# A change to a kernel

A Trainium2 kernel in raw Bass. Each change is traced through the code before it is run; then its result is given, and at the end why.

## The inputs

From the reference program:

~~~python
kernel_name = 'mk_perceiver_d1_seqx_r2_e72c59'
~~~

The reference program's inputs, by name, type and shape:

~~~text
x: float32 [8, 64, 512]
ctx_1024: float32 [8, 1601, 512]
L0_xattn_Wq1: float32 [16, 512, 32]
L0_xattn_Wk1: float32 [16, 512, 32]
L0_xattn_Wv1: float32 [16, 512, 32]
L0_xattn_bv1: float32 [16, 32]
L0_xattn_Wq2: float32 [16, 512, 32]
L0_xattn_Wk2: float32 [16, 512, 32]
L0_xattn_Wv2: float32 [16, 512, 32]
L0_xattn_bv2: float32 [16, 32]
L0_xattn_g1: float32 [512]
L0_xattn_be1: float32 [512]
L0_xattn_g2: float32 [512]
L0_xattn_be2: float32 [512]
L0_xattn_g3: float32 [512]
L0_xattn_be3: float32 [512]
L0_xattn_Wf1: float32 [512, 2048]
L0_xattn_bf1: float32 [2048]
L0_xattn_Wf2: float32 [2048, 512]
L0_xattn_bf2: float32 [512]
L0_attn_Wq: float32 [512, 512]
L0_attn_Wk: float32 [512, 512]
L0_attn_Wv: float32 [512, 512]
L0_attn_conv_q: float32 [512, 4]
L0_attn_conv_k: float32 [512, 4]
L0_attn_conv_v: float32 [512, 4]
L0_attn_Wb: float32 [512, 4]
L0_attn_Wdec: float32 [512, 4]
L0_attn_Wmix: float32 [512, 4]
L0_attn_conv_mix: float32 [4, 4]
L0_attn_mix_bias: float32 [4]
L0_attn_rms_w: float32 [128]
L0_attn_Wo: float32 [512, 512]
L0_ffn_Wg: float32 [512, 8]
L0_ffn_bg: float32 [8]
L0_ffn_W1: float32 [8, 512, 2048]
L0_ffn_W2: float32 [8, 512, 2048]
L0_ffn_W3: float32 [8, 2048, 512]
~~~

## The kernel

This version passes the check below. Parts that the changes do not touch are left out, as marked.

~~~python
from contextlib import ExitStack
import numpy as np
import concourse.bass as bass
import concourse.mybir as mybir
F32 = mybir.dt.float32
F32R = mybir.dt.float32r
U32 = mybir.dt.uint32
ALU = mybir.AluOpType
ACT = mybir.ActivationFunctionType
AX = mybir.AxisListType
P = 128
B, S, D = 8, 64, 512
TOK = B * S
NT = TOK // P
NC = D // P
H, E = 16, 32
NP = H // 2
SCALE = float(E) ** -0.5
CTX = 1601
CW = CTX + 1
G = 256
EPS = 1e-5
MASKED = -3.0e38
HID = 2048
NH = HID // P
GH = 4
NEXP = 8
CAP = int(TOK / NEXP * 1.25)
TAPS = 4
def build(nc, a, out):
    ctx = ExitStack()
    sems = {}
    def sem(name):
        if name not in sems:
            sems[name] = ctx.enter_context(nc.semaphore(name))
        return sems[name]
    base = 2176
    def at(name, offset, shape, dt=F32):
        return nc.alloc_sbuf_tensor_at(name, shape, dt, offset=base + offset)
    sc = ctx.enter_context(nc.psum_tensor("sc", [P, 4, 512], F32))
# ... lines 41 to 43 left out
    bank = [sc[:, 0, :], sc[:, 1, :], sc[:, 2, :], sc[:, 3, :], ring[0][:, :], ring[1][:, :], turnbank[:, :], pv[:, :]]
    ident = at("ident", 0, [P, P])
# ... lines 46 to 50 left out
    nmax = at("nmax", 1536, [P, 2, NP])
    esum = at("esum", 1600, [P, 2, NP])
    rinv = at("rinv", 1664, [P, 2, NP])
    cat = at("cat", 2048, [P, D])
    xa = at("xa", 4096, [P, NT, D])
    R = 12288
    qT = at("qT", R, [P, NC, TOK])
    prob = at("prob", R + 8192, [P, 4, 512])
    wk_h = at("wk_h", R + 16384, [P, NC, D], F32R)
    wk_l = at("wk_l", R + 24576, [P, NC, D], F32R)
    wv_h = at("wv_h", R + 32768, [P, NC, D], F32R)
    wv_l = at("wv_l", R + 40960, [P, NC, D], F32R)
# ... lines 63 to 71 left out
    bv2 = at("bv2", R + 208960, [P, D])
    mix = at("mix", R + 211008, [P, D])
    nm = at("nm", R + 213056, [P, 2, 2, H])
    psum = at("psum", R + 213312, [P, 2, 2, H])
    corr = at("corr", R + 213568, [P, 2, H])
# ... lines 77 to 100 stand in the diff
        return a[name].rearrange("(c p) n -> p c n", p=P)
    def row_dram(name):
        return a[name].partition_broadcast(P)
    block = ctx.enter_context(nc.Block())
    class Chain:
        def __init__(self, eng, name):
            self.eng, self.sem, self.n = eng, sem(name), 0
        def __call__(self, instruction):
            self.n += 1
            instruction.then_inc(self.sem, 1)
            self.eng.wait_ge(self.sem, self.n)
    def over_tiles(v, n=NT):
        return v.unsqueeze(1).to_broadcast([v.shape[0], n, v.shape[1]])
    def over_width(v, w):
        return v.unsqueeze(2).to_broadcast([v.shape[0], v.shape[1], w])
# ... lines 116 to 124 left out
    def norm_apply(dve, n, dst, src, t):
        dve.wait_ge(sem("rstd_ready"), norm_count(n, t))
        return dve.tensor_scalar(dst[:, t, :], src[:, t, :], mv[:, t, 0:1], rstd[:, t:t + 1], ALU.subtract, ALU.mult)
    def norm_center(dve, src, t, gain):
        return dve.scalar_tensor_tensor(src[:, t, :], src[:, t, :], mv[:, t, 0:1], gain, ALU.subtract, ALU.mult)
    def norm_shift(dve, n, dst, src, t, shift):
        dve.wait_ge(sem("rstd_ready"), norm_count(n, t))
        return dve.scalar_tensor_tensor(dst[:, t, :], src[:, t, :], rstd[:, t:t + 1], shift, ALU.mult, ALU.add)
    def norm_affine(dve, link, n, dst, src, t, gain, shift):
        dve.wait_ge(sem("variance_ready"), norm_count(n, t))
        link(norm_center(dve, src, t, gain))
        return norm_shift(dve, n, dst, src, t, shift)
    def sp_self(sp):
# ... lines 138 to 148 stand in the diff
                           pattern=[[-1, P]], channel_multiplier=1).then_inc(sem("ident_ready"), 1)
# ... lines 150 to 165 stand in the diff
        for t in range(NT):
            norm_apply(dve, 0, xa, xin, t).then_inc(sem("normed"), 1)
# ... lines 168 to 289 stand in the diff
            pe.wait_ge(sem("normed"), t + 1)
            for c in range(NC):
                m = pe.transpose(bank[c][:, t * P:(t + 1) * P], xa[:, t, c * P:(c + 1) * P], ident[:, :])
        m.then_inc(sem("turned"), 1)
        pe.wait_ge(sem("turned_copied"), 4)
        for i, b0 in enumerate((0, 4)):
            pe.wait_ge(sem(f"matrix{i}_loaded"), 16)
            for j in range(NC):
# ... lines 298 to 359 stand in the diff
    WIDTHS = (W0, W1)
    FIRST = (0, 512 - W1)
    TILES = (((0, P), (P, P), (2 * P, P)), ((0, P), (P, P), (2 * P, P), (3 * P, W1 - W0)))
    GROUPS = ((0, W0), (W0, W0), (2 * W0, W0), (3 * W0 - 1, W1 + 1))
    NR = 8 * B
# ... lines 365 to 373 left out
    LOADS, JOBS, SEGMENTS = [], [], []
# ... lines 375 to 390 left out
    segment(B - 1, (0, 1), 0, ALL, range(8 * B - 16, 8 * B - 8))
    segment(B - 1, (2,), 1, FAR, range(8 * B - 8, 8 * B - 5))
    segment(B - 1, (3,), 1, NEAR, range(8 * B - 5, 8 * B - 3))
    NX, NJ = len(LOADS), len(JOBS)
    LAST_JOB = [max(k for k in range(NJ) if JOBS[k][1] == x) for x in range(NX)]
    PLAN = [[[] for _ in range(4)] for _ in range(NR)]
    def slots_of(n):
        return 3 if n % 2 else 4
    for first_, last_, rounds_ in SEGMENTS[1:]:
        slots = [(n, s) for n in rounds_ for s in range(slots_of(n))]
# ... lines 401 to 406 stand in the diff
    def value_job(b, c, r):
        return max(k for k in range(NJ) if JOBS[k][0] == "v" and JOBS[k][2] == b
                   and VTILES[JOBS[k][3]][0] == r and JOBS[k][4] in (None, c // 2))
    OWNERS = (("v", "v", "a"), ("v", "a", "v", "a"))
    TURNS = [(n, k) for n in range(NR) for k in range(len(OWNERS[n % 2]))]
# ... lines 412 to 421 left out
    def heads(n):
        c = n % 8 // 2
        return slice(4 * c, 4 * c + 4)
    def score_columns(r):
        return slice(FIRST[r], FIRST[r] + WIDTHS[r])
    X_B = [16 * t + 19 for t in range(NT - 1)]
    def sp_cross(sp):
# ... lines 429 to 435 stand in the diff
                         a["ctxT"][b, :, t0:t0 + w].rearrange("(c p) t -> p c t", p=P)).then_inc(sem(f"ctx_loaded{x % 3}"), 16)
            if x == 4:
                sp.wait_ge(sem("outputs_done"), B)
                for i, name in enumerate(("g2", "be2")):
                    sp.dma_start(rows2[:, i, :], row_dram(name)).then_inc(sem("rows2_loaded"), 16)
    def act_split(act, x):
        w = GROUPS[LOADS[x][1]][1]
        act.wait_ge(sem(f"ctx_loaded{x % 3}"), 16 * (x // 3 + 1))
        if x >= 2:
            act.wait_ge(sem("job_done"), LAST_JOB[x - 2] + 1)
        act.copy(x_h[x % 2][:, :, 0:w], raw[x % 3][:, :, 0:w]).then_inc(sem("ctx_high"), 1)
    def pool_split(pool, x):
        w = GROUPS[LOADS[x][1]][1]
        pool.wait_ge(sem("ctx_high"), x + 1)
# ... lines 450 to 456 stand in the diff
                for k in PLAN[n][s]:
                    if k in LAST_JOB and JOBS[k][1] + 2 < NX:
                        pool_split(pool, JOBS[k][1] + 2)
            if n in X_B:
# ... lines 461 to 465 left out
    def pe_project(pe, k):
        job = JOBS[k]
        x = job[1]
        t0, w = GROUPS[LOADS[x][1]]
        if k >= 2:
            pe.wait_ge(sem("job_copied_v" if k % 2 else "job_copied_a"), k // 2)
        pe.wait_ge(sem("ctx_low"), x + 1)
        if job[0] == "k":
            e = job[3] * P
            for c in range(NC):
                for n, (wt, xt) in enumerate(((wk_h, x_h[x % 2]), (wk_h, x_l[x % 3]), (wk_l, x_h[x % 2]))):
                    m = pe.matmul(ring[k % 2][:, 0:w], wt[:, c, e:e + P], xt[:, c, 0:w],
                                  start=c == 0 and n == 0, stop=c == NC - 1 and n == 2)
        else:
            i, half = job[3], job[4]
            r, j, t = VTILES[i]
            cols = slice(0, D) if half is None else slice(half * G, half * G + G)
            t1 = BASES[r][j] + TILES[r][t][0] - t0
            rows = tile_width(i)
            for c in range(NC):
                for n, (xt, wt) in enumerate(((x_h[x % 2], wv_h), (x_h[x % 2], wv_l), (x_l[x % 3], wv_h))):
                    m = pe.matmul(ring[k % 2][0:rows, 0:cols.stop - cols.start], xt[:, c, t1:t1 + rows], wt[:, c, cols],
                                  start=c == 0 and n == 0, stop=c == NC - 1 and n == 2)
        m.then_inc(sem("job_done"), 1)
    def pe_scores(pe, n):
        b, c, r = n // 8, n % 8 // 2, n % 2
        pe_copied(pe, key_job(b, c, r))
        if n == 0:
            pe.wait_ge(sem("pad_masked"), 1)
            pe.wait_ge(sem("qT_ready"), NC)
        else:
            pe.wait_ge(sem("prob_ready"), 4 * n)
        for j in (0, 1):
            w = W0 if j else WIDTHS[r]
            for i in range(4):
                rows = slice(E * i, E * i + E)
# ... lines 502 to 518 left out
    def pe_outputs(pe, n):
# ... lines 520 to 526 left out
        for j in (0, 1):
            count = len(tiles) - r * j
            for t in range(count):
                i = tile_index(r, j, t)
                rows = tile_width(i)
                for h in range(4):
                    q = (2 * r + j) * S
                    m = pe.matmul(pv[E * h:E * h + E, q:q + S], v[b % 2][0:rows, i, (4 * c + h) * E:(4 * c + h + 1) * E],
                                  pT[0:rows, h * len(tiles) + t, j * S:j * S + S], start=t == 0, stop=t == count - 1)
        m.then_inc(sem("outputs_done"), 1)
    def pe_fold(pe, g):
        pe.wait_ge(sem("outputs_copied"), g + 1)
        for r in (0, 1):
            for j in (0, 1):
                m = pe.matmul(pv[S * j:S * j + S, 2 * P + r * P:3 * P + r * P], part[:, g % 2, (2 * r + j) * S:(2 * r + j + 1) * S],
# ... lines 542 to 551 stand in the diff
            for k in range(max(LAST_JOB[0] + 2, LAST_JOB[x - 1] + 1), LAST_JOB[x] + 1):
                pe_project(pe, k)
            if x >= 2:
                pe_turn_probs(pe, 0, x - 2)
# ... lines 556 to 577 left out
    def job_views(k):
# ... lines 579 to 584 left out
        i, half = job[3], job[4]
        cols = slice(0, D) if half is None else slice(half * G, half * G + G)
        rows = tile_width(i)
        return v[b % 2][0:rows, i, cols], ring[k % 2][0:rows, 0:cols.stop - cols.start]
    def turned_views(n, k):
        rows = block_rows(n)
        return pT[0:rows, 4 * k:4 * k + 4, :].rearrange("p t w -> p (t w)"), turnbank[0:rows, :]
    def act_jobs(act, jobs):
        for k in jobs:
            if k % 2 == 0:
                act.wait_ge(sem("job_done"), k + 1)
                dst, src = job_views(k)
                act.copy(dst, src).then_inc(sem("job_copied_a"), 1)
            if k in LAST_JOB and JOBS[k][1] + 2 < NX:
                act_split(act, JOBS[k][1] + 2)
    def act_turned(act, n, k):
        if turn_owner(n, k) == "a":
            act.wait_ge(sem("tiles_turned"), turn_index(n, k) + 1)
            dst, src = turned_views(n, k)
            act.copy(dst, src).then_inc(sem("turned_a"), 1)
    def act_exp(act, n, i):
# ... lines 606 to 611 left out
        act.activation(prob[:, i, 0:WIDTHS[r]], sc[:, i, score_columns(r)], ACT.Exp, bias=nm[:, b % 2, r, h:h + 1],
                       accum_out=psum[:, b % 2, r, h:h + 1]).then_inc(sem("prob_ready"), 1)
    def act_correction(act, g):
        b, c = g // 4, g % 4
        act.wait_ge(sem("shift_ready"), g + 1)
        act.activation(corr[:, b % 2, 4 * c:4 * c + 4], shift[:, b % 2, 4 * c:4 * c + 4], ACT.Exp)\
           .then_inc(sem("corr_ready"), 1)
    def act_part(act, g):
        act.wait_ge(sem("outputs_done"), B + 2 * g + 2)
        act.copy(part[:, g % 2, :], pv[:, 0:2 * P]).then_inc(sem("outputs_copied"), 1)
    def act_join(act, b):
# ... lines 623 to 631 stand in the diff
                act_jobs(act, jobs[:3])
                act_exp(act, 0, 0)
                act_exp(act, 0, 1)
                act_jobs(act, jobs[3:5])
                act_exp(act, 0, 2)
                act_exp(act, 0, 3)
                act_jobs(act, jobs[5:])
# ... lines 639 to 664 left out
    def dve_jobs(dve, jobs):
        for k in jobs:
            if k % 2:
                dve.wait_ge(sem("job_done"), k + 1)
                dst, src = job_views(k)
                dve.tensor_copy(dst, src).then_inc(sem("job_copied_v"), 1)
    def dve_turned(dve, n, k):
        if turn_owner(n, k) == "v":
            dve.wait_ge(sem("tiles_turned"), turn_index(n, k) + 1)
            dst, src = turned_views(n, k)
            dve.tensor_copy(dst, src).then_inc(sem("turned_v"), 1)
# ... lines 676 to 692 left out
    def dve_mix(dve, link, g):
# ... lines 694 to 703 left out
        dve.tensor_tensor(mixed, folded[:, 1, :, :], mixed, ALU.add).then_inc(sem("group_mixed"), 1)
# ... lines 705 to 707 left out
    def dve_join_shift(dve, link, b):
# ... lines 709 to 711 left out
        dve.tensor_tensor(jf[:, 1, :], jf[:, 2, :], own, ALU.subtract).then_inc(sem("join_shift"), 1)
    def dve_join_factors(dve, link, b):
# ... lines 714 to 717 left out
        link(dve.reciprocal(jf[:, 2, :], jf[:, 1, :]))
        link(dve.tensor_tensor(jf[:, 0, :], jf[:, 0, :], jf[:, 2, :], ALU.mult))
    def dve_join_scale(dve, link, b):
        mixed = mix[:, :].rearrange("p (h e) -> p h e", h=H)
        dve.wait_ge(sem("group_mixed"), 4 * (b + 1))
        link(dve.tensor_tensor(mixed, mixed, over_width(jf[:, 0, :], E), ALU.mult))
    def dve_join_add(dve, link, b):
        k, t = b % 2, b // 2
        r, o = slice(k * S, k * S + S), slice(S - k * S, P - k * S)
        link(dve.tensor_copy(cat[r, :], mix[o, :]))
# ... lines 728 to 737 stand in the diff
                dve_jobs(dve, jobs[:1])
                dve_max(dve, link, 0)
                dve_jobs(dve, jobs[1:])
            if x >= 2:
# ... lines 742 to 795 left out
    def sp_ffn(sp):
        sp.wait_ge(sem("job_done"), NJ)
        sp.dma_start(wf1[:, :, :], w_dram("wf1")).then_inc(sem("matrix0_loaded"), 16)
        sp.dma_start(wf2[:, :, :], w_dram("wf2")).then_inc(sem("matrix1_loaded"), 16)
        sp.wait_ge(sem("outputs_done"), B + NR)
        sp.dma_start(bf2[:, :], row_dram("bf2")).then_inc(sem("rows_loaded"), 16)
        sp.dma_start(bf1[:, :], a["bf1"]).then_inc(sem("rows_loaded"), 16)
        for i, name in enumerate(("g3", "be3")):
            sp.dma_start(rows3[:, i, :], row_dram(name)).then_inc(sem("rows_loaded"), 16)
        sp.dma_start(xres[:, :, :], x_dram).then_inc(sem("x_loaded"), 16)
    def pe_turn(pe, src, n):
        for t in range(NT):
            pe.wait_ge(sem("normed"), NT * n + t + 1)
# ... lines 809 to 811 left out
    def copy_turned(eng, copy, n, chunks, dst):
        eng.wait_ge(sem("turned"), n + 1)
        for c in chunks:
            copy(dst[:, c, :], bank[c]).then_inc(sem("turned_copied"), 1)
# ... lines 816 to 833 left out
    def dve_x_b_end(dve, t):
        norm_shift(dve, 2, xa, xa, t, rows2[:, 1, :]).then_inc(sem("normed"), 1)
    def dve_ffn(dve, link):
        def split(k):
            full, hi, lo = split_views(*SPLITS[k])
            dve.wait_ge(sem("split_high"), 2 + (k + 1 if k < 2 else NC + k + 1))
            dve.tensor_tensor(lo, full, hi.bitcast(F32), ALU.subtract).then_inc(sem("split_low"), 1)
# ... lines 841 to 844 left out
        for c in range(NC):
            dve.wait_ge(sem("split_high"), 2 + 2 + c + 1)
            dve.tensor_tensor(xb_l[:, c, :], bank[c], xb_h[:, c, :].bitcast(F32), ALU.subtract)\
               .then_inc(sem("turned_copied"), 1)
        dve_xor(dve, link)
        dve.wait_ge(sem("rows_loaded"), 64 + 64)
        dve.wait_ge(sem("normed"), 2 * NT + NT)
# ... lines 852 to 861 left out
        for t in range(NT + 1):
# ... lines 863 to 866 left out
            if t >= 1:
                norm_apply(dve, 4, tmp, xa, t - 1).then_inc(sem("normed"), 1)
    def act_ffn(act):
        act.wait_ge(sem("matrix0_loaded"), 32)
        act.wait_ge(sem("round_scored"), NR)
        for what, m in SPLITS:
            full, hi, lo = split_views(what, m)
            if what == "second" and m == 0:
                act.wait_ge(sem("turned"), 3)
                for c in range(NC):
                    act.copy(xb_h[:, c, :], bank[c]).then_inc(sem("split_high"), 1)
                act.wait_ge(sem("rows_loaded"), 64 + 64)
                act.wait_ge(sem("matrix1_loaded"), 32)
            if what == "hidden":
                act.wait_ge(sem("hid_done"), m + 1)
                if m >= 2:
                    act.wait_ge(sem("split_low"), 2 + SPLITS.index(("hidden", m - 2)) + 1)
                    act.wait_ge(sem("down_products"), m - 1)
                act.activation(full, bank[m % 4], ACT.Relu, bias=bf1[:, m:m + 1])
                act.activation(hi, bank[m % 4], ACT.Relu, bias=bf1[:, m:m + 1]).then_inc(sem("split_high"), 1)
            else:
                if m >= 2:
                    act.wait_ge(sem("hid_done" if what == "first" else "down_products"), m - 1)
                act.copy(hi, full).then_inc(sem("split_high"), 1)
    def pe_ffn(pe):
        pe_turn(pe, xa, 2)
        pe.wait_ge(sem("turned_copied"), 12)
        def hidden(m):
            pe.wait_ge(sem("split_low"), 2 + SPLITS.index(("first", m)) + 1)
# ... lines 896 to 900 left out
        def down(m):
            pe.wait_ge(sem("split_low"), 2 + SPLITS.index(("second", m)) + 1)
            pe.wait_ge(sem("split_low"), 2 + SPLITS.index(("hidden", m)) + 1)
# ... lines 904 to 960 left out
    def sp_delta(sp):
        sp.wait_ge(sem("normed"), 3 * NT)
        for i, name in enumerate(("dwk", "dwq", "dwv")):
            sp.dma_start(dw[i][:, :, :], w_dram(name)).then_inc(sem("dw_loaded"), 16)
        for i, name in enumerate(("conv_k", "conv_q", "conv_v")):
            sp.dma_start(conv[:, i, :, :], a[name]).then_inc(sem("delta_small_loaded"), 16)
        sp.dma_start(wgates[:, :, :], w_dram("wgates")).then_inc(sem("delta_small_loaded"), 16)
# ... lines 968 to 970 left out
        sp.dma_start(wg[:, :, :], w_dram("wg")).then_inc(sem("delta_small_loaded"), 16)
        sp.dma_start(bg[:, :], row_dram("bg")).then_inc(sem("delta_small_loaded"), 16)
        sp.dma_start(dwo[:, :, :], w_dram("dwo")).then_inc(sem("dw_loaded"), 16)
    def pool_masks(pool, link):
        pool.wait_ge(sem("outputs_done"), B + NP * B)
        link(pool.iota(zint[:, 0, :], pattern=[[0, P]], base=0, channel_multiplier=1))
        pool.iota(zint[:, 1, :], pattern=[[1, P]], base=0, channel_multiplier=0).then_inc(sem("indices_ready"), 1)
        pool.wait_ge(sem("xor_ready"), 1)
        link(pool.affine_select(out=Z[:, 0, :], in_=Z[:, 0, :], compare_op=ALU.is_gt, fill=0.0, base=0,
                                pattern=[[-1, P]], channel_multiplier=1))
        link(pool.affine_select(out=Z[:, 1, :], in_=Z[:, 1, :], compare_op=ALU.is_gt, fill=0.0, base=0,
                                pattern=[[1, P]], channel_multiplier=-1))
# ... lines 983 to 994 left out
        pool.affine_select(out=sel[:, :, :], in_=sel[:, :, :], compare_op=ALU.not_equal, fill=1.0, base=0,
                           pattern=[[-1, GH], [0, P]], channel_multiplier=1).then_inc(sem("masks_ready"), 1)
# ... lines 997 to 1037 left out
    def dve_delta(dve, link):
# ... lines 1039 to 1041 left out
        for i, g in enumerate((beta, gamma)):
            dve.wait_ge(sem("gate_tanh"), i + 1)
            dve.tensor_scalar(g[:, :], g[:, :], 0.5, 0.5, ALU.mult, ALU.add).then_inc(sem("gates_ready"), 1)
# ... lines 1045 to 1055 left out
        dve.scalar_tensor_tensor(mixr[:, :], trow[:, :], 1.0, mixr[:, :], ALU.add, ALU.mult).then_inc(sem("mix_silu"), 1)
        dve.wait_ge(sem("mix_tanh"), 2)
        dve.tensor_scalar(mixr[:, :], trow[:, :], 0.5, 0.5, ALU.mult, ALU.add).then_inc(sem("gates_ready"), 1)
# ... lines 1059 to 1062 left out
        def dst(n):
# ... lines 1064 to 1107 left out
        for t in range(NT):
            dve.wait_ge(sem("n_ready"), t + 1)
            link(dve.tensor_tensor(four3(xm, t), four3(nT_s, t), over_tiles(mask1[:, :], 4), ALU.mult))
            dve.tensor_tensor(four3(xm, t), over_tiles(ident[:, :], 4), four3(xm, t), ALU.subtract).then_inc(sem("xm_started"), 1)
            dve.wait_ge(sem("nT_ready"), t + 1)
            link(dve.tensor_tensor(four3(xmT, t), four3(nT_all, t), over_tiles(masks[:, 0, :], 4), ALU.mult))
            dve.tensor_tensor(four3(xmT, t), over_tiles(ident[:, :], 4), four3(xmT, t), ALU.subtract).then_inc(sem("xm_started"), 1)
        for t in range(NT):
            dve.wait_ge(sem("qk_done"), t + 1)
            dve.tensor_tensor(four3(qk, t), bank3(turn_bank[t]), over_tiles(incl[:, :], 4), ALU.mult).then_inc(sem("qk_ready"), 1)
# ... lines 1118 to 1125 left out
        for l in range(1, len(LEVELS) - 1):
            for t in range(NT):
                n = NT * (l - 1) + t
                if l < len(LEVELS) - 2:
                    dve.wait_ge(sem("w_done"), n + 1)
                    dve.tensor_tensor(four(xm, t), four(xm, t), bank[4 + t % 2], ALU.subtract).then_inc(sem("xm_ready"), 1)
                dve.wait_ge(sem("wT_done"), n + 1)
                dve.tensor_tensor(four(xmT, t), four(xmT, t), bank[6 + t % 2], ALU.subtract).then_inc(sem("xmT_ready"), 1)
# ... lines 1134 to 1140 left out
        for t in range(NT):
            dve.wait_ge(sem("r2_done"), t + 1)
            dve.tensor_tensor(four(rbuf, t), four(rbuf, t), bank[t], ALU.subtract).then_inc(sem("u_ready"), 1)
# ... lines 1144 to 1151 left out
        for t in range(NT + 1):
            if t < NT:
# ... lines 1154 to 1156 left out
                dve.tensor_scalar(of_tile, of_tile, 1.0 / P, EPS, ALU.mult, ALU.add).then_inc(sem("mean_square"), 1)
# ... lines 1158 to 1161 left out
        for c in (0, 1):
            dve.wait_ge(sem("turned"), 5)
            dve.tensor_scalar(kf[:, c, :], bank[c], rmsw[:, 0:1], None, ALU.mult).then_inc(sem("turned_copied"), 1)
        for t in range(NT):
# ... lines 1166 to 1168 left out
            norm_apply(dve, 5, n2, xa, t).then_inc(sem("normed"), 1)
# ... lines 1170 to 1214 left out
            act.activation(kf[:, c, :], bank[c], ACT.Copy, scale=rmsw[:, 0:1]).then_inc(sem("turned_copied"), 1)
    def pe_delta(pe):
        pe_turn(pe, tmp, 3)
        pe.wait_ge(sem("turned_copied"), 16)
# ... lines 1219 to 1334 left out
        pe.wait_ge(sem("turned_copied"), 20)
# ... lines 1336 to 1341 left out
    FB = HID // D
# ... lines 1343 to 1403 left out
        eng.wait_ge(sem("split_high"), 2 + len(SPLITS) + NC + i + 1)
        return eng.tensor_tensor(w_lo[n % NSLOT][:, :, :], w_raw[n % NSLOT][:, :, :], w_hi[i % 4][:, :, :].bitcast(F32),
                                 ALU.subtract)
    def pool_experts(pool, link):
        pool.wait_ge(sem("turned"), 5)
        link(pool.memset(upper[:, :], 1.0))
        link(pool.affine_select(out=upper[:, :], in_=upper[:, :], compare_op=ALU.is_ge, fill=0.0, base=0,
                                pattern=[[1, P]], channel_multiplier=-1))
# ... lines 1412 to 1419 left out
            piece_low(dve, i).then_inc(sem("split_low"), 1)
# ... lines 1421 to 1499 left out
    def pe_experts(pe):
        pe_turn(pe, n2, 4)
        pe.wait_ge(sem("turned_copied"), 24)
# ... lines 1503 to 1516 left out
        half = NEXP // 2
# ... lines 1518 to 1527 left out
            pe.wait_ge(sem("split_low"), 2 + len(SPLITS) + i + 1)
# ... lines 1529 to 1627 left out
            act.copy(w_hi[i % 4][:, :, :], w_raw[n % NSLOT][:, :, :]).then_inc(sem("split_high"), 1)
    def act_experts(act):
        for t in range(NT):
            act.wait_ge(sem("normed"), 4 * NT + t + 1)
# ... lines 1632 to 1645 left out
        def turned_high(s):
            act.wait_ge(sem("h_turned"), s + 1)
            f = slice(4 * (s % FB), 4 * (s % FB) + 4)
            dst = hT_f[:, :, :] if s % FB == FB - 1 else hT_h[:, f, :]
# ... lines 1650 to 1685 left out
        link = Chain(pool, "pool_chain")
# ... lines 1687 to 1694 left out
        link = Chain(dve, "dve_chain")
# ... lines 1696 to 1748 left out
~~~

## The check

Each version is built for the chip and then run in the instruction-level simulator with its race detector on. The run must end, and the outputs must be finite and agree with the reference within bounds. A version can fail by a data race, a semaphore race, a deadlock, NaN or inf, wrong values, a read of memory that it has not written, or a refusal by the build. The simulator fills memory that was never written with NaN and refuses most reads of bytes that still belong to an earlier tile.

## Change 1, to the kernel above

~~~diff
--- before.py
+++ after.py
@@ -77,24 +77,24 @@
     shift = at("shift", R + 213696, [P, 2, H])
     den = at("den", R + 213824, [P, 2, H])
     jf = at("jf", R + 213952, [P, 3, H])
-    K0 = R + 80064
-    xin = at("xin", K0, [P, NT, D])
-    nT = at("nT", K0 + 8192, [P, NC, TOK])
-    w_in = [at(f"w_in{i}", K0 + 16384 + 8192 * i, [P, NC, D]) for i in range(3)]
-    kT1 = at("kT1", K0 + 40960, [P, NC, TOK])
-    v1 = at("v1", K0 + 49152, [P, NT, D])
-    s1 = at("s1", K0 + 57344, [P, 2, 512])
-    p1 = at("p1", K0 + 61440, [P, 2, 512])
-    pT1 = at("pT1", K0 + 65536, [P, 1024])
-    mask = at("mask", K0 + 69632, [P, S])
-    bv1 = at("bv1", K0 + 69888, [P, D])
-    g1 = at("g1", K0 + 71936, [P, D])
-    be1 = at("be1", K0 + 73984, [P, D])
-    wq2 = at("wq2", K0 + 76032, [P, NC, D])
-    wk2 = at("wk2", K0 + 84224, [P, NC, D])
-    wv2 = at("wv2", K0 + 92416, [P, NC, D])
-    sa = at("sa", K0 + 100608, [P, NT, D])
-    qb1 = at("qb1", R + 8192, [P, B, NP, P])
+    qT1 = at("qT1", R, [P, NC, TOK])
+    kT1 = at("kT1", R + 8192, [P, NC, TOK])
+    bv1 = at("bv1", R + 73728, [P, D])
+    g1 = at("g1", R + 75776, [P, D])
+    be1 = at("be1", R + 77824, [P, D])
+    mask = at("mask", R + 79872, [P, NC, S])
+    w_in = [at(f"w_in{i}", R + 90112 + 8192 * i, [P, NC, D]) for i in range(3)]
+    nT = at("nT", R + 115744, [P, NC, TOK])
+    sa = at("sa", R + 123936, [P, NT, D])
+    p1 = at("p1", R + 132128, [P, 2, 1024])
+    xin = at("xin", R + 145472, [P, NT, D])
+    wk2 = at("wk2", R + 153664, [P, NC, D])
+    wv2 = at("wv2", R + 161856, [P, NC, D])
+    v1 = at("v1", R + 172096, [P, NT, H, E + 1])
+    v1s = at("v1s", R + 180544, [P, NT, H, E + 1])
+    s1 = at("s1", R + 188992, [P, 1024])
+    pT1 = at("pT1", R + 193088, [P, 1024])
+    wq2 = at("wq2", R + 198720, [P, NC, D])
     x_dram = a["x"].rearrange("b s d -> (b s) d").rearrange("(t p) d -> p t d", p=P)
     out_dram = out.rearrange("b s d -> (b s) d").rearrange("(t p) d -> p t d", p=P)
     def w_dram(name):
@@ -138,11 +138,10 @@
         sp.dma_start(xin[:, :, :], x_dram).then_inc(sem("x_loaded"), 16)
         for i, name in enumerate(("wq1", "wk1", "wv1")):
             sp.dma_start(w_in[i][:, :, :], w_dram(name)).then_inc(sem(f"matrix{i}_loaded"), 16)
-        for dst, name in ((bv1, "bv1"), (g1, "g1"), (be1, "be1")):
+        for dst, name in ((bv1, "bv1"), (g1, "g1"), (be1, "be1"), (bv2, "bv2")):
             sp.dma_start(dst[:, :], row_dram(name)).then_inc(sem("rows_loaded"), 16)
-        sp.dma_start(bv2[:, :], row_dram("bv2")).then_inc(sem("rows_loaded"), 16)
-        for dst, name in ((wq2, "wq2"), (wk2, "wk2"), (wv2, "wv2")):
-            sp.dma_start(dst[:, :, :], w_dram(name)).then_inc(sem("w2_loaded"), 16)
+        sp.dma_start(wk2[:, :, :], w_dram("wk2")).then_inc(sem("wk2_loaded"), 16)
+        sp.dma_start(wv2[:, :, :], w_dram("wv2")).then_inc(sem("wv2_loaded"), 16)
     def pool_self(pool, link):
         link(pool.memset(ident[:, :], 0.0))
         pool.affine_select(out=ident[:, :], in_=ident[:, :], compare_op=ALU.not_equal, fill=1.0, base=0,
@@ -150,16 +149,25 @@
         link(pool.memset(mhalf[:, :], -0.5))
         for t in range(NT):
             norm_rstd(pool, link, 0, t)
-        link(pool.memset(mask[:, :], 0.0))
+        link(pool.memset(mask[:, :, :], 0.0))
         for i, half in enumerate((slice(0, S), slice(S, P))):
-            pool.affine_select(out=mask[half, :], in_=mask[half, :], compare_op=ALU.is_ge, fill=MASKED, base=0,
-                               pattern=[[-1, S]], channel_multiplier=1).then_inc(sem("mask_ready"), 1)
+            pool.affine_select(out=mask[half, :, :], in_=mask[half, :, :], compare_op=ALU.is_ge, fill=MASKED, base=0,
+                               pattern=[[0, NC], [-1, S]], channel_multiplier=1).then_inc(sem("mask_ready"), 1)
             pool.wait_ge(sem("mask_ready"), i + 1)
+        for i, v_ in enumerate((v1, v1s)):
+            pool.memset(v_[:, :, :, E:E + 1], 1.0).then_inc(sem("ones_ready"), 1)
+            pool.wait_ge(sem("ones_ready"), i + 1)
         link(pool.memset(ones[:, :], 1.0))
+        pool_split(pool, 0)
+        pool_split(pool, 1)
         for t in range(NT):
             norm_rstd(pool, link, 1, t)
+    def values_copy(copy, t, swapped, half):
+        to = slice(half * S, half * S + S)
+        of = slice(S - half * S, P - half * S) if swapped else to
+        dst = (v1s if swapped else v1)[to, t, :, 0:E]
+        copy(dst, bank[4 + t][of, :].rearrange("p (h e) -> p h e", h=H)).then_inc(sem("v1_copied"), 1)
     def dve_self(dve, link):
-        dve.memset(qb1[:, 0:B // 2, :, :], 0.0).then_inc(sem("qb1_zeroed"), 1)
         dve.wait_ge(sem("x_loaded"), 16)
         for t in range(NT):
             norm_stats(dve, link, xin, t)
@@ -168,122 +176,112 @@
         for c in (0, 1):
             dve.wait_ge(sem("turned"), 1)
             dve.tensor_copy(nT[:, c, :], bank[c]).then_inc(sem("turned_copied"), 1)
-        dve.memset(qb1[:, B // 2:B, :, :], 0.0).then_inc(sem("qb1_zeroed"), 1)
-        dve.wait_ge(sem("qb1_zeroed"), 2)
-        for c in range(NC):
+        dve.wait_ge(sem("rows_loaded"), 64)
+        dve.wait_ge(sem("normed"), NT)
+        link(dve.tensor_tensor(xa[:, :, :], xa[:, :, :], over_tiles(bv1[:, :]), ALU.add))
+        for c in (0, 1):
             dve.wait_ge(sem("self_proj_done"), c + 1)
-            for g in (0, 1):
-                dve.tensor_scalar(qb1[32 * g:32 * g + 32, :, 2 * c + g // 2, (g % 2) * S:(g % 2) * S + S],
-                                  bank[c][32 * g:32 * g + 32, :].rearrange("p (b s) -> p b s", b=B),
-                                  SCALE, None, ALU.mult).then_inc(sem("qb1_filled_v"), 1)
+            dve.tensor_scalar(qT1[:, c, :], bank[c], SCALE, None, ALU.mult).then_inc(sem("self_qk_copied"), 1)
+        dve.wait_ge(sem("split_high"), 1)
+        dve.tensor_tensor(wk_l[:, :, :], wk2[:, :, :], wk_h[:, :, :].bitcast(F32), ALU.subtract).then_inc(sem("split_low"), 1)
         for c in (0, 1):
             dve.wait_ge(sem("self_proj_done"), NC + c + 1)
-            dve.tensor_copy(kT1[:, c, :], bank[4 + c]).then_inc(sem("self_kv_copied"), 1)
-        for t in (0, 1):
+            dve.tensor_copy(kT1[:, c, :], bank[4 + c]).then_inc(sem("self_qk_copied"), 1)
+        nmax16 = nmax[:, :, :].rearrange("p a b -> p (a b)")
+        def shifted(t):
+            dve.wait_ge(sem("scores_done"), t + 1)
+            if t > 0:
+                dve.wait_ge(sem("p1_ready"), t)
+            else:
+                dve.wait_ge(sem("mask_ready"), 2)
+            dve.tensor_tensor(s1[:, :].rearrange("p (i k) -> p i k", i=4), sc[:, :, 0:G],
+                              over_tiles(mask[:, :, :].rearrange("p c k -> p (c k)"), 4), ALU.add).then_inc(sem("s1_masked"), 1)
+            dve.wait_ge(sem("s1_masked"), t + 1)
+            link(dve.tensor_reduce(nmax16, s1[:, :].rearrange("p (h k) -> p h k", h=H), AX.X, ALU.max, negate=True))
+            dve.tensor_tensor(s1[:, :].rearrange("p (h k) -> p h k", h=H), s1[:, :].rearrange("p (h k) -> p h k", h=H),
+                              over_width(nmax16, S), ALU.add).then_inc(sem("s1_ready"), 1)
+        def values_swapped(t, halves):
             dve.wait_ge(sem("self_proj_done"), 2 * NC + t + 1)
-            dve.tensor_copy(v1[:, t, :], bank[t]).then_inc(sem("self_kv_copied"), 1)
-        def score_rows(b):
-            return s1[:, b % 2, :].rearrange("p (h t) -> p h t", h=NP)
-        def maxima(b):
-            k, rows = b % 2, score_rows(b)
-            dve.wait_ge(sem("scores_done"), b + 1)
-            if b >= 2:
-                dve.wait_ge(sem("p1_ready"), b - 1)
-            link(dve.tensor_tensor(rows, bank[k].rearrange("p (h t) -> p h t", h=NP), over_tiles(mask[:, :], NP), ALU.add))
-            link(dve.tensor_reduce(nmax[:, k, :], rows, AX.X, ALU.max, negate=True))
-        def take_maxima(b):
-            dve.tensor_tensor(score_rows(b), score_rows(b), over_width(nmax[:, b % 2, :], S), ALU.add)\
-               .then_inc(sem("s1_ready"), 1)
-        def copy_turned_probs(b):
-            r = slice((b % 2) * S, (b % 2) * S + S)
-            dve.wait_ge(sem("probs_turned"), b + 1)
-            dve.tensor_copy(pT1[r, 0:512], bank[2 + 2 * (b % 2)][0:S, :]).then_inc(sem("probs_copied_v"), 1)
-        def rest(b):
-            k, r = b % 2, slice((b % 2) * S, (b % 2) * S + S)
-            dve.wait_ge(sem("p1_ready"), b + 1)
-            link(dve.tensor_reduce(esum[:, k, :], p1[:, k, :].rearrange("p (h t) -> p h t", h=NP), AX.X, ALU.add))
-            link(dve.reciprocal(rinv[:, k, :], esum[:, k, :]))
-            dve.wait_ge(sem("outputs_done"), b + 1)
-            for odd in (0, 1):
-                q = slice(odd * S, odd * S + S)
-                dve.tensor_tensor(sa[r, b // 2, :].rearrange("p (n h e) -> p n h e", n=NP, h=2)[:, :, odd, :],
-                                  bank[6 + k][q, :].rearrange("p (n h e) -> p n h e", n=NP, h=2)[:, :, odd, :],
-                                  over_width(rinv[q, k, :], E), ALU.mult).then_inc(sem("sa_written"), 1)
-        dve.wait_ge(sem("mask_ready"), 2)
-        for b in (0, 1):
-            maxima(b)
-            take_maxima(b)
-        for t in range(NT):
-            copy_turned_probs(2 * t)
-            copy_turned_probs(2 * t + 1)
-            for b in (2 * t + 2, 2 * t + 3):
-                if b < B:
-                    maxima(b)
-                    take_maxima(b)
-            rest(2 * t)
-            rest(2 * t + 1)
-            dve.wait_ge(sem("sa_written"), 4 * (t + 1))
-            if t == 0:
-                dve.wait_ge(sem("rows_loaded"), 64)
-                dve.wait_ge(sem("normed"), NT)
-            link(dve.tensor_tensor(sa[:, t, :], sa[:, t, :], bv1[:, :], ALU.add))
+            for half in halves:
+                values_copy(dve.tensor_copy, t, True, half)
+        shifted(0)
+        dve.wait_ge(sem("split_high"), 2)
+        dve.tensor_tensor(wv_l[:, :, :], wv2[:, :, :], wv_h[:, :, :].bitcast(F32), ALU.subtract).then_inc(sem("split_low"), 1)
+        values_swapped(0, (0, 1))
+        values_swapped(1, (0,))
+        shifted(1)
+        values_swapped(2, (0, 1))
+        values_swapped(3, (0,))
+        def normalised(t):
+            dve.wait_ge(sem("outputs_done"), 2 * (t + 1))
+            for q in (0, 1):
+                out = bank[6 + q][:, 0:8 * (E + 1)].rearrange("p (m e) -> p m e", e=E + 1)
+                link(dve.reciprocal(rinv[:, q, :], out[:, :, E]))
+                dve.tensor_tensor(sa[:, t, :].rearrange("p (m q n) -> p m q n", m=2, q=2)[:, :, q, :].rearrange("p m (i e) -> p m i e", i=4),
+                                  out[:, :, 0:E].rearrange("p (m i) e -> p m i e", m=2),
+                                  rinv[:, q, :].rearrange("p (m i) -> p m i", m=2).unsqueeze(3).to_broadcast([P, 2, 4, E]),
+                                  ALU.mult).then_inc(sem("sa_written"), 1)
+            dve.wait_ge(sem("sa_written"), 2 * (t + 1))
             link(dve.tensor_tensor(sa[:, t, :], sa[:, t, :], xa[:, t, :], ALU.add))
             norm_stats(dve, link, sa, t)
             norm_affine(dve, link, 1, xa, sa, t, g1[:, :], be1[:, :]).then_inc(sem("normed"), 1)
+        for t in range(NT):
+            if t + 2 < NT:
+                shifted(t + 2)
+            normalised(t)
+        dve_jobs(dve, EARLY)
         for c in (0, 1):
             dve.wait_ge(sem("turned"), 2)
             dve.tensor_copy(nT[:, c, :], bank[c]).then_inc(sem("turned_copied"), 1)
-        dve.wait_ge(sem("split_high"), 1)
-        dve.tensor_tensor(wk_l[:, :, :], wk2[:, :, :], wk_h[:, :, :].bitcast(F32), ALU.subtract).then_inc(sem("split_low"), 1)
-        dve.wait_ge(sem("split_high"), 2)
-        dve.tensor_tensor(wv_l[:, :, :], wv2[:, :, :], wv_h[:, :, :].bitcast(F32), ALU.subtract).then_inc(sem("split_low"), 1)
     def act_self(act):
         for c in (2, 3):
             act.wait_ge(sem("turned"), 1)
             act.copy(nT[:, c, :], bank[c]).then_inc(sem("turned_copied"), 1)
-        act.wait_ge(sem("qb1_zeroed"), 2)
-        for c in range(NC):
+        for c in (2, 3):
             act.wait_ge(sem("self_proj_done"), c + 1)
-            for g in (2, 3):
-                act.mul(qb1[32 * g:32 * g + 32, :, 2 * c + g // 2, (g % 2) * S:(g % 2) * S + S],
-                        bank[c][32 * g:32 * g + 32, :].rearrange("p (b s) -> p b s", b=B),
-                        SCALE).then_inc(sem("qb1_filled_a"), 1)
+            act.mul(qT1[:, c, :], bank[c], SCALE).then_inc(sem("self_qk_copied"), 1)
+        act.wait_ge(sem("wk2_loaded"), 16)
+        act.copy(wk_h[:, :, :], wk2[:, :, :]).then_inc(sem("split_high"), 1)
         for c in (2, 3):
             act.wait_ge(sem("self_proj_done"), NC + c + 1)
-            act.copy(kT1[:, c, :], bank[4 + c]).then_inc(sem("self_kv_copied"), 1)
-        for t in (2, 3):
+            act.copy(kT1[:, c, :], bank[4 + c]).then_inc(sem("self_qk_copied"), 1)
+        def exponentials(t):
+            act.wait_ge(sem("s1_ready"), t + 1)
+            if t >= 2:
+                act.wait_ge(sem("probs_turned"), t - 1)
+            act.activation(p1[:, t % 2, :], s1[:, :], ACT.Exp).then_inc(sem("p1_ready"), 1)
+        def values(t):
             act.wait_ge(sem("self_proj_done"), 2 * NC + t + 1)
-            act.copy(v1[:, t, :], bank[t]).then_inc(sem("self_kv_copied"), 1)
-        def exponentials(b):
-            k = b % 2
-            act.wait_ge(sem("s1_ready"), b + 1)
-            if b >= 2:
-                act.wait_ge(sem("probs_turned"), b - 1)
-                act.wait_ge(sem("sa_written"), 2 * (b - 1))
-            act.activation(p1[:, k, :], s1[:, k, :], ACT.Exp).then_inc(sem("p1_ready"), 1)
-        def copy_turned_probs(b):
-            r = slice((b % 2) * S, (b % 2) * S + S)
-            act.wait_ge(sem("probs_turned"), b + 1)
-            act.copy(pT1[r, 512:1024], bank[3 + 2 * (b % 2)][0:S, :]).then_inc(sem("probs_copied_a"), 1)
+            for half in (0, 1):
+                values_copy(act.copy, t, False, half)
+            if t % 2:
+                values_copy(act.copy, t, True, 1)
+        act.wait_ge(sem("wv2_loaded"), 16)
+        act.copy(wv_h[:, :, :], wv2[:, :, :]).then_inc(sem("split_high"), 1)
         exponentials(0)
+        values(0)
+        values(1)
         exponentials(1)
-        for t in range(NT):
-            copy_turned_probs(2 * t)
-            copy_turned_probs(2 * t + 1)
-            for b in (2 * t + 2, 2 * t + 3):
-                if b < B:
-                    exponentials(b)
+        act_split(act, 0)
+        values(2)
+        values(3)
+        act_split(act, 1)
+        for t in range(NT):
+            act.wait_ge(sem("probs_turned"), t + 1)
+            if t >= 1:
+                act.wait_ge(sem("outputs_done"), 2 * t)
+            for q in (0, 1):
+                act.copy(pT1[:, q * 512:(q + 1) * 512], bank[4 + q]).then_inc(sem("probs_copied"), 1)
+            if t + 2 < NT:
+                exponentials(t + 2)
+        act_jobs(act, EARLY[:1])
         for c in (2, 3):
             act.wait_ge(sem("turned"), 2)
             act.copy(nT[:, c, :], bank[c]).then_inc(sem("turned_copied"), 1)
-        act.wait_ge(sem("outputs_done"), B)
-        act.wait_ge(sem("w2_loaded"), 48)
-        act.copy(wk_h[:, :, :], wk2[:, :, :]).then_inc(sem("split_high"), 1)
-        act.copy(wv_h[:, :, :], wv2[:, :, :]).then_inc(sem("split_high"), 1)
-        act_split(act, 0)
+        act_jobs(act, EARLY[1:])
         for c in range(NC):
             act.wait_ge(sem("self_proj_done"), 2 * NC + NT + c + 1)
-            act.mul(qT[:, c, :], bank[4 + c], SCALE).then_inc(sem("qT_ready"), 1)
+            act.mul(qT[:, c, :], bank[c], SCALE).then_inc(sem("qT_ready"), 1)
     def pe_self(pe):
         pe.wait_ge(sem("ident_ready"), 1)
         for t in range(NT):
@@ -298,62 +296,73 @@
                 for c in range(NC):
                     m = pe.matmul(bank[b0 + j], w_in[i][:, c, j * P:(j + 1) * P], nT[:, c, :], start=c == 0, stop=c == NC - 1)
                 m.then_inc(sem("self_proj_done"), 1)
+        def scores(t):
+            if t > 0:
+                pe.wait_ge(sem("s1_masked"), t)
+            for c in range(NC):
+                for j in (0, 1):
+                    for i in range(4):
+                        rows, b = slice(E * i, E * i + E), 2 * t + j
+                        m = pe.matmul(sc[S * j:S * j + S, i, c * S:(c + 1) * S], qT1[rows, c, b * S:(b + 1) * S],
+                                      kT1[rows, c, b * S:(b + 1) * S], start=True, stop=True)
+            m.then_inc(sem("scores_done"), 1)
+        def values(t):
+            for c in range(NC):
+                m = pe.matmul(bank[4 + t], nT[:, c, t * P:(t + 1) * P], w_in[2][:, c, :], start=c == 0, stop=c == NC - 1)
+            m.then_inc(sem("self_proj_done"), 1)
+        def turn_probs(t):
+            pe.wait_ge(sem("p1_ready"), t + 1)
+            if t == 0:
+                pe.wait_ge(sem("v1_copied"), 4 * NT)
+            else:
+                pe.wait_ge(sem("probs_copied"), 2 * t)
+            for u in range(8):
+                m = pe.transpose(bank[4 + u // 4][:, (u % 4) * P:(u % 4 + 1) * P], p1[:, t % 2, u * P:(u + 1) * P], ident[:, :])
+            m.then_inc(sem("probs_turned"), 1)
+        def outputs(t):
+            pe.wait_ge(sem("probs_copied"), 2 * (t + 1))
+            if t > 0:
+                pe.wait_ge(sem("sa_written"), 2 * t)
+            else:
+                pe.wait_ge(sem("ones_ready"), 2)
+            for m_ in (0, 1):
+                for i in range(4):
+                    for j in (0, 1):
+                        for q in (0, 1):
+                            rows, u, h, k = slice(q * S, q * S + S), 2 * i + m_, 8 * m_ + 4 * q + i, 4 * m_ + i
+                            vv = v1 if q == j else v1s
+                            m = pe.matmul(bank[6 + q][j * S:j * S + S, k * (E + 1):(k + 1) * (E + 1)],
+                                          pT1[rows, u * P + j * S:u * P + j * S + S], vv[rows, t, h, :], start=True, stop=True)
+                            if (m_, i, j) == (1, 3, 1):
+                                m.then_inc(sem("outputs_done"), 1)
+        pe.wait_ge(sem("self_qk_copied"), 2 * NC)
+        scores(0)
         pe.wait_ge(sem("matrix2_loaded"), 16)
-        for t in range(NT):
-            pe.wait_ge(sem("qb1_filled_v"), 2 * (t + 1))
-            pe.wait_ge(sem("qb1_filled_a"), 2 * (t + 1))
-            for c in range(NC):
-                m = pe.matmul(bank[t], nT[:, c, t * P:(t + 1) * P], w_in[2][:, c, :], start=c == 0, stop=c == NC - 1)
-            m.then_inc(sem("self_proj_done"), 1)
-        def scores(b):
-            if b >= 2:
-                pe.wait_ge(sem("s1_ready"), b - 1)
-            for p in range(NP):
-                m = pe.matmul(bank[b % 2][:, p * S:(p + 1) * S], qb1[:, b, p, :], kT1[:, p // 2, b * S:(b + 1) * S],
-                              start=True, stop=True)
-            m.then_inc(sem("scores_done"), 1)
-        def turn_probs(b):
-            k = b % 2
-            pe.wait_ge(sem("p1_ready"), b + 1)
-            if b >= 2:
-                pe.wait_ge(sem("probs_copied_v"), b - 1)
-                pe.wait_ge(sem("probs_copied_a"), b - 1)
-            for p in range(NP):
-                m = pe.transpose(bank[2 + 2 * k + p // 4][0:S, (p % 4) * P:(p % 4 + 1) * P], p1[:, k, p * S:(p + 1) * S],
-                                 ident[:, :])
-            m.then_inc(sem("probs_turned"), 1)
-        def both_outputs(t):
-            pe.wait_ge(sem("probs_copied_v"), 2 * t + 2)
-            pe.wait_ge(sem("probs_copied_a"), 2 * t + 2)
-            if t >= 1:
-                pe.wait_ge(sem("sa_written"), 4 * t)
-            for p in range(NP):
-                for k in (0, 1):
-                    r = slice(k * S, k * S + S)
-                    m = pe.matmul(bank[6 + k][:, p * S:(p + 1) * S], pT1[r, p * P:(p + 1) * P], v1[r, t, p * S:(p + 1) * S],
-                                  start=True, stop=True)
-                    if p == NP - 1:
-                        m.then_inc(sem("outputs_done"), 1)
-        pe.wait_ge(sem("self_kv_copied"), NC + NT)
-        scores(0)
+        values(0)
+        values(1)
         scores(1)
-        for t in range(NT):
-            turn_probs(2 * t)
-            turn_probs(2 * t + 1)
-            for b in (2 * t + 2, 2 * t + 3):
-                if b < B:
-                    scores(b)
-            both_outputs(t)
+        values(2)
+        values(3)
+        for t in range(NT):
+            turn_probs(t)
+            if t + 2 < NT:
+                scores(t + 2)
+            outputs(t)
+        pe.wait_ge(sem("split_low"), 2)
+        for k in EARLY[:2]:
+            pe_project(pe, k)
         for t in range(NT):
             pe.wait_ge(sem("normed"), 1 * NT + t + 1)
             for c in range(NC):
                 m = pe.transpose(bank[c][:, t * P:(t + 1) * P], xa[:, t, c * P:(c + 1) * P], ident[:, :])
         m.then_inc(sem("turned"), 1)
+        for k in EARLY[2:]:
+            pe_project(pe, k)
         pe.wait_ge(sem("turned_copied"), 8)
-        pe.wait_ge(sem("w2_loaded"), 48)
+        pe.wait_ge(sem("wq2_loaded"), 16)
         for j in range(NC):
             for c in range(NC):
-                m = pe.matmul(bank[4 + j], wq2[:, c, j * P:(j + 1) * P], nT[:, c, :], start=c == 0, stop=c == NC - 1)
+                m = pe.matmul(bank[j], wq2[:, c, j * P:(j + 1) * P], nT[:, c, :], start=c == 0, stop=c == NC - 1)
             m.then_inc(sem("self_proj_done"), 1)
     W0, W1 = 384, 449
     BASES = ((0, W0), (3 * W0, 2 * W0))
@@ -401,6 +410,7 @@
         for k in range(first_, last_):
             n, s = slots[(k - first_) * len(slots) // (last_ - first_)]
             PLAN[n][s].append(k)
+    EARLY = range(3)
     def key_job(b, c, r):
         return max(k for k in range(NJ) if JOBS[k][0] == "k" and JOBS[k][2:4] == (b, c)
                    and LOADS[JOBS[k][1]][1] // 2 == r)
@@ -429,7 +439,8 @@
         for x, (b, g) in enumerate(LOADS):
             t0, w = GROUPS[g]
             if x == 2:
-                sp.wait_ge(sem("normed"), NT)
+                sp.dma_start(wq2[:, :, :], w_dram("wq2")).then_inc(sem("wq2_loaded"), 16)
+                sp.wait_ge(sem("normed"), 2 * NT)
             elif x > 2:
                 sp.wait_ge(sem("job_done"), LAST_JOB[x - 3] + 1)
             sp.dma_start(raw[x % 3][:, :, 0:w],
@@ -450,7 +461,7 @@
         pool.tensor_tensor(x_l[x % 3][:, :, 0:w], raw[x % 3][:, :, 0:w], x_h[x % 2][:, :, 0:w].bitcast(F32), ALU.subtract)\
             .then_inc(sem("ctx_low"), 1)
     def pool_cross(pool, link):
-        for x in range(6):
+        for x in range(2, 6):
             pool_split(pool, x)
         for n in range(NR):
             for s in range(4):
@@ -542,10 +553,7 @@
                               ident[:, :], start=True, stop=True)
         m.then_inc(sem("cross_folded"), 1)
     def pe_cross(pe):
-        pe.wait_ge(sem("split_low"), 2)
-        for k in range(LAST_JOB[0] + 2):
-            if k < 2:
-                pe.wait_ge(sem("qT_ready"), k + 1)
+        for k in range(len(EARLY), LAST_JOB[0] + 2):
             pe_project(pe, k)
         pe_scores(pe, 0)
         for x in (1, 2, 3):
@@ -623,9 +631,8 @@
         act.wait_ge(sem("join_shift"), b + 1)
         act.activation(jf[:, 0, :], jf[:, 1, :], ACT.Exp).then_inc(sem("join_ready"), 1)
     def act_cross(act):
-        act_split(act, 1)
         for x in (0, 1, 2, 3):
-            jobs = range(LAST_JOB[x - 1] + 1 if x else 0, LAST_JOB[x] + 1)
+            jobs = range(LAST_JOB[x - 1] + 1 if x else len(EARLY), LAST_JOB[x] + 1)
             if x != 1:
                 act_jobs(act, jobs)
             else:
@@ -728,10 +735,10 @@
         link(dve.tensor_tensor(cat[r, :], cat[r, :], mix[r, :], ALU.add))
         dve.tensor_tensor(xa[r, t, :], xa[r, t, :], cat[r, :], ALU.add).then_inc(sem("cross_added"), 1)
     def dve_cross(dve, link):
-        dve.wait_ge(sem("turned_copied"), 8)
+        dve.wait_ge(sem("qT_ready"), NC)
         dve.memset(sc[S:P, :, FIRST[1] + W0:512], MASKED).then_inc(sem("pad_masked"), 1)
         for x in (0, 1, 2, 3):
-            jobs = range(LAST_JOB[x - 1] + 1 if x else 0, LAST_JOB[x] + 1)
+            jobs = range(LAST_JOB[x - 1] + 1 if x else len(EARLY), LAST_JOB[x] + 1)
             if x != 1:
                 dve_jobs(dve, jobs)
             else:
~~~

### Trace

1. Hunks, in order.
- Layout: new SBUF offsets; `qT1` at R, `kT1` at R+8192, `mask` [P,4,64], `v1`/`v1s` [P,4,16,33], `s1` [P,1024], `p1` [P,2,1024]; `qb1` removed.
- `sp_self`: `wk2_loaded`, `wv2_loaded` replace `w2_loaded`.
- `pool_self`: wider mask, ones columns (`ones_ready`), `pool_split` 0 and 1 moved here.
- `values_copy`: reads `bank[4+t]`, increments `v1_copied`.
- `dve_self`, `act_self`, `pe_self`: scores per token tile in `sc` (banks 0-3), values in banks 4-7, turned probabilities in banks 4-5, outputs in banks 6-7, early jobs in `ring` (banks 4-5), second query in banks 0-3.
- `EARLY = range(3)`; `sp_cross` loads `wq2`, waits `normed` 8 before load 2.
- Cross functions start at job 3; `dve_cross` waits `qT_ready` 4.

2. Layout, offsets from R. `bv1` 73728, `g1` 75776, `be1` 77824-79872, `mask` 79872-80896. `w_in` 90112-114688, `nT` 115744-123936, `sa` to 132128, `p1` to 140320. `xin` 145472-153664, `wk2` to 161856, `wv2` to 170048. `v1` is 4·16·33·4 = 8448 bytes, 172096-180544; `v1s` to 188992, `s1` to 193088, `pT1` to 197184, `wq2` 198720-206912, below `bv2` at 208960. These are disjoint. The offsets of `raw`, `x_h`, `x_l`, `kT`, `v` are in left-out lines, so their aliasing cannot be checked.

3. Projections and score banks. `self_proj_done` 1-4 are q in banks 0-3, 5-8 are k in banks 4-7. `self_qk_copied` has 4 DVE and 4 ACT increments, and PE waits for `2 * NC` = 8, the full total. So `scores(0)` (banks 0-3) and `values(0..3)` (banks 4-7) follow every q and k copy. In `scores`, row tile i writes bank i, so different row tiles never share a bank. `scores(t)` waits `s1_masked` t, the only read of `sc` for tile t-1.

4. `s1` and `p1`. `shifted(t)` waits `p1_ready` t, the exponential that read `s1`. `exponentials(2)` waits `probs_turned` 1 before overwriting slot 0, `exponentials(3)` waits 2. The rewrite of `nmax16` in `shifted(1)` follows `p1_ready` 1, which follows `s1_ready` 1. Closed.

5. Count of `v1_copied`. ACT: 2+3+2+3 = 10. DVE: 2+1+2+1 = 6. Total 16 = `4 * NT`, so `turn_probs(0)` waits the full count. Every half of `v1` and `v1s` is written: `v1s` half 1 comes from DVE for t = 0, 2 and from ACT for t = 1, 3.

6. Do ACT and DVE read one value bank together? For t = 0:
- ACT `values(0)`: `act.wait_ge(sem("self_proj_done"), 2 * NC + t + 1)` = 9, then half 0 reads `bank[4][0:64]`, half 1 reads `bank[4][64:128]`.
- DVE `values_swapped(0, (0, 1))`: the same wait, 9; half 0 has `of = slice(64, 128)`, half 1 has `of = slice(0, 64)`.
Both engines read all four quadrants of bank 4. What orders them? ACT waits `s1_ready` 1 in `exponentials(0)`, raised by `shifted(0)`, which precedes the DVE copies. DVE waits `split_high` 2, raised by the `wv_h` copy, which precedes the ACT copies. The next DVE wait on ACT is `p1_ready` 1 in `shifted(1)`, after its copies and raised before ACT's. Neither engine waits on `v1_copied`. The two sets of reads have no order.

7. The other tiles. t = 1: ACT reads `bank[5][0:64]`, `[64:128]`, then `[0:64]`; DVE reads `[64:128]`, so quadrants 2-3 are shared. t = 2 repeats t = 0 on bank 6: ACT's `values(2)` follows `s1_ready` 2, DVE's `values_swapped(2, ...)` comes directly after the instruction that raises it. t = 3 shares quadrants 2-3 of bank 7. The Trainium skill, "PSUM — Partial Sum Buffer", states that a ScalarE read and a VectorE read of one bank and quadrant at once raise a collision error, reads against reads included, with wrong data for the readers. The removed code gave DVE banks 0-1 and ACT banks 2-3 for values; the new code drops that split. Opposite half order in t = 0 is timing only, no wait enforces it. This is an unordered PSUM bank conflict present on every schedule.

8. Banks 4-7 afterwards. `turn_probs(t)` waits `probs_copied` 2t (ACT only). The copy into `pT1` waits `outputs_done` 2t. `outputs(t)` waits `sa_written` 2t, and `normalised(t)` waits `outputs_done` 2(t+1); each call increments twice, 8 = B in total, matching `B + 2 * g + 2`. Row tile q writes bank 6+q only. Each matmul has `start=True, stop=True` on its own 33 columns, with no accumulation to lose.

9. Values. `s1` column index is i·256 + c·64 + k. Transpose block u = 2i+m_ holds c = 2m_ and 2m_+1, so rows q give c = 2m_+q, head 4c+i = 8m_+4q+i, equal to `h`. Output partitions j·64 pick batch j; `v1` rows q hold batch q, `v1s` rows q hold batch 1-q, matching `vv = v1 if q == j else v1s`. The `sa` view (m, q, i, e) puts head 8m+4q+i in order. Column E sums probabilities against 1.0. `bv1` is added into `xa` once, after `turned` 1, `normed` 4 and `rows_loaded` 64.

10. Deadlock check. PE `scores(1)` needs `s1_masked` 1; DVE before it needs `split_high` 1, which ACT raises after q copies and `wk2_loaded`. `turn_probs(0)` needs ACT past `act_split(act, 0)`, which needs `ctx_loaded0`; loads 0 and 1 are issued without waits. Pool's `pool_split(pool, 1)` needs `act_split(act, 1)`, reached before the probability copies, and `norm_rstd(…, 1, t)` follows. `scores(2)` needs `s1_masked` 2, given earlier; `shifted(2)` needs `scores_done` 3, issued after `turn_probs(0)`. No cycle appears.

11. Early jobs. Jobs 0 and 1 write banks 4, 5 after `outputs(3)` waited `probs_copied` 8. Job 2 waits `job_copied_a` 1, raised by `act_jobs(act, EARLY[:1])`. The second transposes into banks 0-3 follow `normed` 5, after `shifted(2)`; `shifted(3)` is covered since `turn_probs(3)` waited `p1_ready` 4. The second query waits `turned_copied` 8. `qT` overwrites `qT1` after later matmuls complete. The memset into `sc` waits `qT_ready` 4. Destinations in `job_views` for key jobs are left out.

12. Weighing. No build refusal shows in the printed lines: single PSUM inputs, SBUF inputs starting at partition 0, matmul operands on matching partitions. The printed counts close and the index mapping agrees. The one fault standing is steps 6-7: unordered ACT and DVE reads of banks 4-7, met first at bank 4 after `self_proj_done` 9. The forecast is a PSUM bank conflict reported as a data race; a pass would require the detector to ignore read-against-read pairs.

Verdict before the run: it fails with a data race (chance of passing: 30 in 100).

### Result

The version failed with a data race.

~~~text
PsumBankConflict: PSUM bank conflict (core 0): Activation READ(ring0) and the earlier DVE READ(ring0) both use PSUM bank 4, partitions 0-31, and nothing orders them: the earlier instruction is DVE instruction #26 and engine Activation is only synchronized with DVE instructions through #23.
Prior Instruction I-928 : DVE TensorCopy out=[dt.float32@v1s_105_set+135168:[[2112, 64], [33, 16], [1, 32]]] in=[dt.float32@ring0_set:[[512, 64], [1, 512]]]  update:S[v1_copied]++1
Current Instruction I-3631 : ACT TensorCopy wait:S[self_proj_done]>=9 out=[dt.float32@v1_104_set:[[2112, 64], [33, 16], [1, 32]]] in=[dt.float32@ring0_set:[[512, 64], [1, 512]]]  update:S[v1_copied]++1
~~~

## Trying a fix

Steps 6 and 7 found this fault: the message's ACT copy waiting `self_proj_done` 9 is in `values(0)`, and DVE instruction #26 is a `values_swapped(0, (0, 1))` copy reading bank 4, partitions 0-31. ACT is synchronized only through #23. Each tile needs a handoff counted separately.

~~~diff
--- before.py
+++ after.py
@@ -163,9 +163,9 @@
         for t in range(NT):
             norm_rstd(pool, link, 1, t)
-    def values_copy(copy, t, swapped, half):
+    def values_copy(copy, who, t, swapped, half):
         to = slice(half * S, half * S + S)
         of = slice(S - half * S, P - half * S) if swapped else to
         dst = (v1s if swapped else v1)[to, t, :, 0:E]
-        copy(dst, bank[4 + t][of, :].rearrange("p (h e) -> p h e", h=H)).then_inc(sem("v1_copied"), 1)
+        copy(dst, bank[4 + t][of, :].rearrange("p (h e) -> p h e", h=H)).then_inc(sem(f"v1_copied_{who}"), 1)
     def dve_self(dve, link):
         dve.wait_ge(sem("x_loaded"), 16)
@@ -204,5 +204,5 @@
             dve.wait_ge(sem("self_proj_done"), 2 * NC + t + 1)
             for half in halves:
-                values_copy(dve.tensor_copy, t, True, half)
+                values_copy(dve.tensor_copy, "v", t, True, half)
         shifted(0)
         dve.wait_ge(sem("split_high"), 2)
@@ -253,8 +253,9 @@
         def values(t):
             act.wait_ge(sem("self_proj_done"), 2 * NC + t + 1)
+            act.wait_ge(sem("v1_copied_v"), (2, 3, 5, 6)[t])
             for half in (0, 1):
-                values_copy(act.copy, t, False, half)
+                values_copy(act.copy, "a", t, False, half)
             if t % 2:
-                values_copy(act.copy, t, True, 1)
+                values_copy(act.copy, "a", t, True, 1)
         act.wait_ge(sem("wv2_loaded"), 16)
         act.copy(wv_h[:, :, :], wv2[:, :, :]).then_inc(sem("split_high"), 1)
@@ -314,5 +315,6 @@
             pe.wait_ge(sem("p1_ready"), t + 1)
             if t == 0:
-                pe.wait_ge(sem("v1_copied"), 4 * NT)
+                pe.wait_ge(sem("v1_copied_v"), 6)
+                pe.wait_ge(sem("v1_copied_a"), 10)
             else:
                 pe.wait_ge(sem("probs_copied"), 2 * t)
~~~

DVE's cumulative counts 2, 3, 5 and 6 put its reads of each value bank before ACT's. PE still waits for all 6 + 10 = 16 copies. DVE needs only `split_high` 2 and `p1_ready` 1 from ACT, both raised before `values(0)`, so no cycle appears. The risk is one more semaphore and a fault hidden behind this one, above all in the aliasing of `raw`, `x_h`, `x_l`, `kT` and `v`, whose lines are left out. Chance of passing: 68 in 100.

The patched version passed the check.

The pass confirms that waits on `v1_copied_v` order the readers of banks 4-7 in the simulator; the patched version was not run on a chip. It cures the fault, keeping the change's copies and giving up the overlap of both engines on one value bank. For t = 1 and 3, ACT's first copy reads partitions 0-63, which DVE leaves alone, so its wait is earlier than the quadrant rule needs. The feared aliasing faults did not show.

## Why change 1 failed

The rule comes from the Trainium skill, "PSUM — Partial Sum Buffer", and the message agrees with it: two engines may not use one bank and quadrant at once, reads included. Before the change each value bank had one reader, DVE for banks 0-1 and ACT for banks 2-3. A chip would be harmed if the reads overlap, since the page reports a collision error and wrong data for the readers (not run).

The trace in hindsight. The forecast was right, by the right cause. Step 6 decided it, and step 7 supplied the rule; its conflicts on banks 5-7 are not named in the message, and the patched version orders them together with bank 4, so no run tested them alone. The message settles step 12's doubt: the detector does report read-against-read pairs. One remark in step 12 is too wide: not every SBUF input starts at partition 0, since the second `affine_select` reads `mask[half, :, :]` from partition 64. It has one tensor input, and the verdict does not rest on it. Steps 2 and 11 left aliasing and key-job destinations open on left-out lines; the patched version keeps that layout and those jobs and passes, which settles them for the simulator only.

To carry over. When a change splits the evacuation of one PSUM result between ScalarE and VectorE, list bank and quadrant for every copy. A shared wait on the producer does not order the two readers, so each bank and quadrant needs a single reading engine, or an order between the two readers, by a direct wait or by a chain of waits.
